# A change to a kernel

A Trainium2 kernel in raw Bass. Each change is traced through the code before it is run; then its result is given, and at the end why.

## The inputs

From the reference program:

~~~python
kernel_name = 'mk_gnn_preln_d4_gnn_r32_be0a08'
~~~

The reference program's inputs, by name, type and shape:

~~~text
x: float32 [3125, 128]
src: int32 [103125]
dst: int32 [103125]
edge_attr_64: float32 [103125, 64]
edge_type_16: int32 [103125]
edge_weight1: float32 [103125, 1]
node_type_8: int32 [3125]
node_vec1: float32 [3125, 1]
L0_gnn_msg_W1: float32 [256, 128]
L0_gnn_msg_b1: float32 [128]
L0_gnn_msg_W2: float32 [128, 128]
L0_gnn_msg_b2: float32 [128]
L0_gnn_upd_W1: float32 [256, 128]
L0_gnn_upd_b1: float32 [128]
L0_gnn_upd_W2: float32 [128, 128]
L0_gnn_upd_b2: float32 [128]
L0_gnn_att_W1: float32 [256, 128]
L0_gnn_att_b1: float32 [128]
L0_gnn_att_W2: float32 [128, 1]
L0_gnn_att_b2: float32 [1]
L0_gnn_glb_W: float32 [128, 128]
L0_gnn_glb_b: float32 [128]
L1_gnn_eps: float32 []
L1_gnn_W1: float32 [128, 128]
L1_gnn_b1: float32 [128]
L1_gnn_gamma: float32 [128]
L1_gnn_beta: float32 [128]
L1_gnn_W2: float32 [128, 128]
L1_gnn_b2: float32 [128]
L2_gnn_type_emb: float32 [8, 128]
L2_gnn_Wk: float32 [256, 128]
L2_gnn_Wq: float32 [256, 128]
L2_gnn_Wv: float32 [256, 128]
L2_gnn_rel_scale: float32 [16, 8]
L2_gnn_Wo: float32 [128, 128]
L2_gnn_bo: float32 [128]
L2_gnn_Wskip: float32 [256, 128]
L2_gnn_gamma: float32 [128]
L2_gnn_beta: float32 [128]
L3_gnn_Wq: float32 [128, 128]
L3_gnn_bq: float32 [128]
L3_gnn_Wk: float32 [128, 128]
L3_gnn_bk: float32 [128]
L3_gnn_Wv: float32 [128, 128]
L3_gnn_bv: float32 [128]
L3_gnn_We: float32 [64, 8]
L3_gnn_be: float32 [8]
L3_gnn_Wc1: float32 [1, 32]
L3_gnn_bc1: float32 [32]
L3_gnn_Wc2: float32 [32, 8]
L3_gnn_bc2: float32 [8]
L3_gnn_Wd1: float32 [1, 16]
L3_gnn_bd1: float32 [16]
L3_gnn_Wd2: float32 [16, 8]
L3_gnn_bd2: float32 [8]
L3_gnn_Wo: float32 [128, 128]
L3_gnn_bo: float32 [128]
L3_gnn_gamma: float32 [128]
L3_gnn_beta: float32 [128]
~~~

## The kernel

This version passes the check below. Parts that the changes do not touch are left out, as marked.

~~~python
import numpy as np
import concourse.bass as bass
from concourse import mybir
from contextlib import ExitStack
f32 = mybir.dt.float32
i32 = mybir.dt.int32
bf16 = mybir.dt.bfloat16
ALU = mybir.AluOpType
ACT = mybir.ActivationFunctionType
AX = mybir.AxisListType
P = 128
N = 3125
E = 103125
F = 128
NB = -(-N // P)
# ... lines 16 to 23 left out
ds = bass.ds
# ... lines 25 to 37 left out
    def sem(self, name):
        self.sems.append(self.nc.alloc_semaphore(name=name))
        return self.sems[-1]
# ... lines 41 to 55 left out
    k["before"] = top.sb("before", [P, P])
# ... lines 57 to 144 left out
class EdgeTerms:
# ... lines 146 to 190 left out
        for to, source in jobs:
# ... lines 192 to 227 left out
    def begin_vector(self, dve):
        nc = self.nc
        dve.sem_inc(self.hots, 2)
# ... lines 231 to 241 left out
    def begin_tensor(self, pe):
        pe.sem_inc(self.turned, 2)
        pe.sem_inc(self.done, 2)
# ... lines 245 to 263 left out
    def begin_scalar(self, act):
        act.sem_inc(self.moved, 2)
        act.sem_inc(self.hidden, 2)
# ... lines 267 to 278 left out
def sort_edges(nc, k, key_col, lo_col, keys, rec, chunk_block, ps, scratch, tag, a, ends, loads):
# ... lines 280 to 283 left out
    with ExitStack() as ctx:
# ... lines 285 to 293 left out
        with ExitStack() as ctx2:
# ... lines 295 to 350 left out
            def _(pe):
                for j in range(2):
                    pe.sem_inc(used[j], 1)
# ... lines 354 to 429 left out
        with ExitStack() as ctx2:
            s = Core(nc, ctx2)
            SLOTS = 4
# ... lines 433 to 437 left out
            run = s.sb("run" + tag, [P, 2, G, NB])
            junk = s.sb("junk" + tag, [P, 2, G, P])
            found = s.sb("found" + tag, [P, 2, G, NB + 2])
# ... lines 441 to 443 left out
            pos = s.sb("pos" + tag, [P, SLOTS, G], i32)
# ... lines 445 to 450 left out
            admitted = s.sem("admitted" + tag)
            sent = [[s.sem(f"sent{j}{g}" + tag) for g in range(G)] for j in range(SLOTS)]
# ... lines 453 to 477 left out
            def _(dve):
                dve.sem_inc(used, 2)
                dve.sem_inc(chosen, 2)
                nc.vector.memset(found[:, :, :, NB + 1], WHOLE)
                def ahead(i, j, n):
# ... lines 483 to 490 left out
                    for g in range(n):
                        last = nc.vector.scalar_tensor_tensor(junk[:, b, g, :], krow[:, b, g, :], key_col[:, ds(at + g, 1)], k["before"][:, :],
                                                              ALU.is_equal, ALU.mult, accum_out=found[:, b, g, NB:NB + 1])
                    last.then_inc(used, 1)
                    terms.hot_types(dve, i, j, n == G)
                def positions(i, j, n, again):
                    b = j % 2
                    if n < G:
                        nc.vector.tensor_scalar(found[:, b, 0:n, NB + 1], pad_col[:, NC - n:NC], WHOLE, None, ALU.add)
                    dve.wait_ge(looked, i * 4 + (j + 1))
                    nc.vector.tensor_tensor(found[:, b, 0:n, 0:NB], ps[:, 2 + b, 0:n * NB].rearrange("p (g t) -> p g t", g=n), hot_hi[:, b, 0:n, :], ALU.mult).then_inc(chosen, 1)
                    dve.wait_ge(chosen, i * 4 + (j + 3))
                    nc.vector.tensor_reduce(slot[:, b, 0:n], found[:, b, 0:n, :], AX.X, ALU.add).then_inc(summed, 1)
# ... lines 504 to 506 left out
                    if again:
                        for g in range(n):
                            dve.wait_ge(sent[j][g], i * 16)
                    dve.wait_ge(split, i * 8 + (2 * j + 2))
                    nc.vector.scalar_tensor_tensor(pos[:, j, 0:n], place[:, b, 0:n], NV + 1 - 1.0 / P, share[:, b, 0:n], ALU.mult, ALU.add).then_inc(placed, 1)
# ... lines 512 to 524 left out
            def _(pe):
                pe.sem_inc(added, 2)
# ... lines 527 to 531 left out
                def step(i, j, n, after):
# ... lines 533 to 543 left out
                    for g in range(n):
                        done = nc.tensor.matmul(ps[:, 2 + b, g * NB:(g + 1) * NB], hot_lo_t[:, b, g, :], run[:, b, g, :],
# ... lines 546 to 556 left out
                step(QUADS, 0, G, (QUADS, 1, False))
                step(QUADS, 1, tail, None)
            @block.scalar
            def _(act):
                act.sem_inc(kept, 2)
                def step(i, j, n, after, again):
                    b = j % 2
                    act.wait_ge(counted, i * 4 + (j + 1))
                    nc.scalar.activation(run[:, b, 0:n, :].rearrange("p g t -> p (g t)"), ps[:, 0, 0:n * NB], ACT.Copy).then_inc(copied, 1)
                    if after is not None:
                        terms.fill(act, *after)
                    if again:
                        for g in range(n):
                            act.wait_ge(sent[j][g], i * 16)
                    nc.scalar.activation(out[:, j, 0:n, 0:2], keys[:, ds(i * CH + j * G, n), :], ACT.Copy).then_inc(named, 1)
                    act.wait_ge(terms.done, i * 4 + (j + 3))
                    nc.scalar.activation(out[:, j, 0:n, 2:W_REC], ps[:, 4 + b, 0:n * 3 * H].rearrange("p (g w) -> p g w", g=n), ACT.Copy).then_inc(kept, 1)
                terms.begin_scalar(act)
                terms.fill(act, 0, 0)
                for j in range(SLOTS):
                    step(0, j, G, (0, j + 1) if j + 1 < SLOTS else (1, 0), False)
                with act.Fori(1, QUADS) as i:
                    for j in range(SLOTS):
                        step(i, j, G, (i, j + 1) if j + 1 < SLOTS else (i + 1, 0), True)
                step(QUADS, 0, G, (QUADS, 1, False), True)
                step(QUADS, 1, tail, None, True)
            @block.gpsimd
            def _(pool):
                def step(i, j, n):
                    pool.wait_ge(placed, i * 4 + (j + 1))
                    pool.wait_ge(named, i * 4 + (j + 1))
# ... lines 588 to 595 stand in the diff
                step(QUADS, 0, G)
                step(QUADS, 1, tail)
                for j in range(SLOTS):
                    for g in range(G):
                        pool.wait_ge(sent[j][g], 16 * (QUADS + (j == 0 or (j == 1 and g < tail))))
def sorted_index(nc, k, w, rec, g, a, ps):
    NT = -(-NV // P)
    T = 8
    W = rec.shape[1]
    with ExitStack() as ctx:
        c = Core(nc, ctx)
        r = c.sb("rec_in", [P, NV + 1, W])
        turned_sb = c.sb("loc_t", [P, NT, P], bf16)
        turned_src = c.sb("src_t", [P, NT, P])
        kind = c.sb("node_kind", [T, NP], i32)
        shared = c.sb("kind_hot_then_hidden", [HIDC, NP])
        kind_hot, hid = shared[0:T, :], shared
        row = c.sb("vec_row", [1, NP])
        tet = c.sb("tet_first", [P, NP])
        blk = c.sb("blk_f", [1, NV])
        first = c.sb("first_of", [P, NT])
        ids = r[:, :, :].rearrange("p v w -> p (v w)")[:, 0:NT * P].rearrange("p (t n) -> p t n", t=NT)
        lead = c.sb("lead_id", [1, 1])
        loaded, split, turned, moved, stored = c.sem("rec_loaded"), c.sem("rec_split"), c.sem("loc_turned"), c.sem("loc_moved"), c.sem("loc_stored")
        padded, kind_in, vec_in = c.sem("node_padded"), c.sem("kind_loaded"), c.sem("vec_loaded")
        hotted, tet_made, tet_kept = c.sem("kind_hot"), c.sem("tet_made"), c.sem("tet_kept")
        tet_stored = c.sem("tet_stored")
        vec_made, vec_kept, cons_out, cons_biased = c.sem("vec_made"), c.sem("vec_kept"), c.sem("cons_out"), c.sem("cons_biased")
        scaled, led, based, made, ids_stored = c.sem("blk_scaled"), c.sem("ids_led"), c.sem("ids_based"), c.sem("ids_made"), c.sem("ids_stored")
        block = ctx.enter_context(nc.Block())
        full = NV // P
# ... lines 627 to 939 left out
U = 8
# ... lines 941 to 950 left out
def attention_messages(nc, k, w, g, table, ht, ps, tag):
    with ExitStack() as ctx:
# ... lines 953 to 965 left out
        admitted, passed = c.sem("adm" + tag), c.sem("passed" + tag)
        gathered = [[c.sem(f"gat{j}{q}" + tag) for q in range(U)] for j in range(RING)]
        rows_in = [c.sem(f"rin{j}" + tag) for j in range(2)]
        hots = c.sem("hots" + tag)
        spread = c.sem("spread" + tag)
        summed, cut, dotted = c.sem("summed" + tag), c.sem("cut" + tag), c.sem("dotted" + tag)
        gated, weighted, added = c.sem("gated" + tag), c.sem("weighted" + tag), c.sem("added" + tag)
        block = ctx.enter_context(nc.Block())
        CH = RING * U
        PR = U // 2
        @block.sync
        def _(sp):
            for j in range(RING):
                sp.dma_start(idx[:, j, :], g["src"][:, j * U:(j + 1) * U]).then_inc(indexed[j], 16)
            with sp.Fori(0, LOOPS) as i:
                for j in range(RING):
                    sp.wait_ge(hots, i * RING + (j + 1))
                    sp.dma_start(rows[:, j % 2, :], g["loc_row"][ds((i * CH + j * U) * P, U * P)].rearrange("(o n) -> o n", o=1)
                                 .to_broadcast([P, U * P])).then_inc(rows_in[j % 2], 16)
                    for q in range(U):
                        sp.wait_ge(gathered[j][q], i * 16 + 16)
                    sp.sem_inc(passed, 1)
                    sp.dma_start(idx[:, j, :], g["src"][:, ds(i * CH + (CH + j * U), U)]).then_inc(indexed[j], 16)
            for j in range(RING):
                sp.wait_ge(indexed[j], 16 * (LOOPS + 1))
        @block.gpsimd
        def _(pool):
            with pool.Fori(0, LOOPS) as i:
                for j in range(RING):
                    pool.wait_ge(indexed[j], i * 16 + 16)
                    for q in range(U):
                        if q % 2 == 0:
# ... lines 998 to 1005 stand in the diff
            dve.sem_inc(dotted, CH)
            for t in range(NB):
                dve.wait_ge(row_made, t + 1)
                nc.vector.tensor_tensor(here[:, t, :], ps[:, t % 7, 0:2 * F], w["bias0"][:, :], ALU.add).then_inc(row_kept, 1)
            def hot_nodes(i, j):
                dve.wait_ge(rows_in[j % 2], i * (RING // 2 * 16) + (j // 2 * 16 + 16))
                dve.wait_ge(spread, i * (RING * PR) + (j * PR))
                for at in range(0, U * P, 2 * P):
                    last = nc.vector.tensor_scalar(hot_t[:, j % 2, at:at + 2 * P], rows[:, j % 2, at:at + 2 * P], k["part"][:, 0:1], None, ALU.is_equal)
                last.then_inc(hots, 1)
            def dot_att(i, j, m):
                dve.wait_ge(summed, i * (RING * PR) + (j * PR + m + 1))
                if m == 0:
                    dve.wait_ge(gated, i * RING + (j + 1))
                for q in (2 * m, 2 * m + 1):
                    nc.vector.scalar_tensor_tensor(prod[:, j % 2, q, :], there[:, j, q, F:2 * F], 0.0, w["att_w2"][:, :],
                                                   ALU.max, ALU.mult, accum_out=dot[:, j % 2, q:q + 1]).then_inc(dotted, 1)
            def weigh(i, j, m):
                if m == 0:
                    dve.wait_ge(gated, i * RING + (j + 3))
                    dve.wait_ge(added, i * CH + (j * U + U))
                for q in (2 * m, 2 * m + 1):
                    nc.vector.tensor_scalar(hot_s[:, j % 2, q, :], k["iota"][:, :], g["loc"][:, ds(i * CH + (j * U + q), 1)],
                                            att[:, j % 2, q:q + 1], ALU.is_equal, ALU.mult).then_inc(weighted, 1)
            def combine(i, j, before, after):
                for m in range(PR):
                    if before is not None:
                        weigh(*before, m)
                    for q in (2 * m, 2 * m + 1):
                        dve.wait_ge(gathered[j][q], i * 16 + 16)
# ... lines 1036 to 1056 left out
        def _(act):
            act.sem_inc(cut, RING * PR)
            act.sem_inc(gated, 2)
# ... lines 1060 to 1068 left out
        def _(pe):
            pe.sem_inc(spread, 2 * PR)
            pe.sem_inc(added, 2 * U)
# ... lines 1072 to 1111 left out
def collect(nc, k, ps, acc_t, sums, n_sums, tag, scale=None):
    with ExitStack() as ctx:
# ... lines 1114 to 1118 left out
        def _(dve):
            if n_sums:
                nc.vector.tensor_copy(sums[:, :], wide(ps)[:, NP:NP + n_sums]).then_inc(out, 1)
            else:
                dve.sem_inc(out, 1)
# ... lines 1124 to 1170 left out
class PlaceChunks:
    def __init__(self, nc, k, c, order):
# ... lines 1173 to 1189 left out
        self.sent = c.sem("chunks_sent")
# ... lines 1191 to 1199 left out
        for row, to in ((self.g["src_row"], self.rows[:, :, 0:P]), (self.g["loc_row"], self.near[:, :, :])):
# ... lines 1201 to 1236 left out
    def send(self, pool):
# ... lines 1238 to 1240 left out
        for t in range(TILES1):
            self.nc.gpsimd.indirect_dma_start(self.order.table, bass.IndirectOffsetOnAxis(self.place[:, t:t + 1], 0),
                                              self.rows[:, t, :], None).then_inc(self.sent, 16)
        pool.wait_ge(self.sent, 16 * TILES1)
# ... lines 1245 to 1265 left out
        which, first, count = self.part(n)
# ... lines 1267 to 1273 left out
        which, first, count = self.part(n)
        to = (self.order.src, self.order.loc)[which]
# ... lines 1276 to 1402 left out
TABLES = 4
# ... lines 1404 to 1407 left out
def neighbour_adds(nc, k, order, rows, sums, dense, ps, tag):
    with ExitStack() as ctx:
# ... lines 1410 to 1434 left out
        admitted = c.sem("admitted" + tag)
        sent = [c.sem(f"sent{t}" + tag) for t in range(TABLES)]
# ... lines 1437 to 1453 left out
        def _(dve):
# ... lines 1455 to 1476 left out
            def place(i, h, first):
                dve.wait_ge(shifted, half(i, h, 1) + 1)
                if not first:
                    for t in range(TABLES):
                        dve.wait_ge(sent[t], half(i, h, 16 * QUADS) - 16 * QUADS)
# ... lines 1482 to 1527 left out
        def _(act):
# ... lines 1529 to 1542 left out
            def take(i, h, q, first):
                act.wait_ge(summed, quad(i, h, q + 1))
                if not first:
                    for t in range(TABLES):
                        act.wait_ge(sent[t], i * (32 * QUADS) + 16 * (h * QUADS + q - 2 * QUADS + 1))
# ... lines 1548 to 1646 left out
        def _(pool):
# ... lines 1648 to 1652 left out
            def step(i, h, first):
                pool.wait_ge(placed, half(i, h, 1) + 1)
                for q in range(QUADS):
                    pool.wait_ge(made, quad(i, h, q + 1))
                    for t in range(TABLES):
                        if not (first and h == 0 and q == 0):
                            pool.wait_ge(sent[t], i * (32 * QUADS) + 16 * (h * QUADS + q))
                        pool.sem_inc(admitted, 1)
                        nc.gpsimd.indirect_dma_start(sums[t], bass.IndirectOffsetOnAxis(idx[:, h, 4 * q + t:4 * q + t + 1], 0),
                                                     out[:, h, 4 * q + t, :], None, compute_op=ALU.add).then_inc(sent[t], 16)
# ... lines 1663 to 1667 left out
            for t in range(TABLES):
                pool.wait_ge(sent[t], 32 * QUADS * GROUPS)
# ... lines 1670 to 1778 left out
def edge_products(nc, k, g, table, wide_row, here, width, got, spool, ps, tag, terms=None):
    with ExitStack() as ctx:
# ... lines 1781 to 1787 left out
        indexed, admitted, hots, spread = c.sem("indexed" + tag), c.sem("adm" + tag), c.sem("hots" + tag), c.sem("spread" + tag)
        multiplied, summed = c.sem("multiplied" + tag), c.sem("headed" + tag)
        gathered = [[c.sem(f"gat{j}{q}" + tag) for q in range(U)] for j in range(2)]
# ... lines 1791 to 1809 left out
        def _(act):
            if spool is not None:
                with act.Fori(0, ITERS) as i:
                    for j in range(2):
                        for q in range(U):
                            act.wait_ge(gathered[j][q], i * 16 + 16)
                        act.dma_start(spool[:, ds(i * CH + j * U, U), :], there[:, j, :, F:wide_row]).then_inc(spooled[j], 16)
# ... lines 1817 to 1819 left out
        def _(pool):
            def gather(i, j, again):
                pool.wait_ge(indexed, i * 2 + (j + 1))
                if again and spool is not None:
                    pool.wait_ge(spooled[j], i * 16)
                for q in range(U):
                    if q % 2 == 0:
                        pool.wait_ge(multiplied, i * (2 * PR) + (j * PR + q // 2 + 1))
                        pool.sem_inc(admitted, 1)
                    nc.gpsimd.indirect_dma_start(there[:, j, q, :], None, table,
                                                 bass.IndirectOffsetOnAxis(idx[:, j, q:q + 1], 0)).then_inc(gathered[j][q], 16)
# ... lines 1831 to 1836 left out
        def _(dve):
            dve.sem_inc(hots, 2)
            dve.sem_inc(multiplied, 2 * PR)
# ... lines 1840 to 1845 left out
            def combine(i, j):
# ... lines 1847 to 1851 left out
                for m in range(PR):
                    for q in (2 * m, 2 * m + 1):
                        dve.wait_ge(gathered[j][q], i * 16 + 16)
# ... lines 1855 to 1874 left out
        def _(pe):
            pe.sem_inc(spread, 2 * PR)
# ... lines 1877 to 1892 left out
def hgt_pass(nc, k, g, table, query, rec, low, ps):
    tag = "2"
    GROUPS = RING * LOOPS
    with ExitStack() as ctx:
# ... lines 1897 to 1910 left out
        found = c.sb("found_most" + tag, [P, 2])
# ... lines 1912 to 1917 left out
        admitted, landed, hots, spread = c.sem("adm" + tag), c.sem("landed" + tag), c.sem("hots" + tag), c.sem("spread" + tag)
# ... lines 1919 to 1923 left out
        gathered = [[c.sem(f"fetched{j}_{q}_" + tag) for q in range(U)] for j in range(RING)]
        indexed = [c.sem(f"indexed{j}" + tag) for j in range(RING)]
        rows_in = [c.sem(f"rin{j}" + tag) for j in range(2)]
        rel_in = [c.sem(f"rel_in{j}" + tag) for j in range(2)]
        block = ctx.enter_context(nc.Block())
        CH = RING * U
        HALF = U // 2
        records = rec.rearrange("(p v) w -> p v w", p=P)[:, :, 2 + 2 * H:2 + 3 * H]
        @block.sync
        def _(sp):
            for j in range(RING):
                sp.dma_start(idx[:, j, :], g["src"][:, j * U:(j + 1) * U]).then_inc(indexed[j], 16)
            with sp.Fori(0, LOOPS) as i:
                for j in range(RING):
                    sp.wait_ge(hots, i * RING + (j + 1))
                    sp.dma_start(rows[:, j % 2, :], g["loc_row"][ds((i * CH + j * U) * P, U * P)].rearrange("(o n) -> o n", o=1)
                                 .to_broadcast([P, U * P])).then_inc(rows_in[j % 2], 16)
                    sp.wait_ge(scaled, i * RING + (j + 1))
                    sp.dma_start(rel[:, j % 2, :, :], records[:, ds(i * CH + j * U, U), :]).then_inc(rel_in[j % 2], 16)
                    for q in range(U):
                        sp.wait_ge(gathered[j][q], i * 16 + 16)
                    sp.sem_inc(landed, 1)
                    sp.dma_start(idx[:, j, :], g["src"][:, ds(i * CH + (CH + j * U), U)]).then_inc(indexed[j], 16)
            for j in range(2):
                sp.wait_ge(rel_in[j], 16 * LOOPS * RING // 2)
            for j in range(RING):
                sp.wait_ge(indexed[j], 16 * (LOOPS + 1))
        @block.gpsimd
        def _(pool):
            with pool.Fori(0, LOOPS) as i:
                for j in range(RING):
                    pool.wait_ge(indexed[j], i * 16 + 16)
# ... lines 1956 to 1963 stand in the diff
            dve.sem_inc(scaled, 2)
            dve.sem_inc(placed, RING * PIECES)
            nc.vector.memset(shift[:, :], FAR).then_inc(prepared, 1)
            nc.vector.memset(low[:, :], FAR).then_inc(prepared, 1)
            nc.vector.tensor_scalar(empty[:, :], g["loc"][:, :], 0.0, -FAR, ALU.is_lt, ALU.mult).then_inc(prepared, 1)
            nc.vector.tensor_copy(begun[:, :], g["block"][:, :].rearrange("o (n u) -> o n u", u=U)[:, :, 0]).then_inc(prepared, 1)
            for t in range(NB):
                dve.wait_ge(row_made, t + 1)
                nc.vector.tensor_copy(here[:, t, :], ps[:, t % 7, 0:F]).then_inc(row_kept, 1)
            dve.wait_ge(starts, 1)
            nc.vector.tensor_copy(begun_all[:, :], ps[:, WORK, 0:GROUPS]).then_inc(prepared, 1)
            dve.wait_ge(prepared, 5)
            nc.vector.tensor_tensor(passed[:, :, :], k["iota"][:, None, 0:NB].to_broadcast([P, GROUPS, NB]),
                                    begun_all[:, :].rearrange("p (n o) -> p n o", o=1).to_broadcast([P, GROUPS, NB]), ALU.is_lt).then_inc(prepared, 1)
            dve.wait_ge(prepared, 6)
            nc.vector.tensor_scalar(passed[:, :, :], passed[:, :, :], 2 * FAR, FAR, ALU.mult, ALU.subtract).then_inc(prepared, 1)
            dve.wait_ge(prepared, 7)
            def targets(i, j):
                dve.wait_ge(rows_in[j % 2], i * (RING // 2 * 16) + (j // 2 * 16 + 16))
                for at in range(0, U * P, PIECE * P):
                    last = nc.vector.tensor_scalar(hot_t[:, j % 2, at:at + PIECE * P], rows[:, j % 2, at:at + PIECE * P], k["part"][:, 0:1], None, ALU.is_equal)
                last.then_inc(hots, 1)
            def product(i, j, h):
                for q in range(h * HALF, (h + 1) * HALF):
                    dve.wait_ge(gathered[j][q], i * 16 + 16)
                dve.wait_ge(spread, i * (2 * RING) + (2 * j + h + 1))
                nc.vector.tensor_tensor(prod[:, j % 2, h * HALF:(h + 1) * HALF, :], there[:, j, h * HALF:(h + 1) * HALF, 0:F],
                                        ps[:, WORK, :].rearrange("p (q f) -> p q f", q=HALF), ALU.mult).then_inc(multiplied, 1)
            def logits(i, j, first):
                at = i * CH + j * U
                b = j % 2
# ... lines 1995 to 2012 left out
            def running(i, j, first):
                b = j % 2
                dve.wait_ge(turned, i * RING + (j + 1))
                nc.vector.tensor_reduce(found[:, b:b + 1], ps[:, WORK, 0:P], AX.X, ALU.max).then_inc(reduced, 1)
# ... lines 2017 to 2019 left out
                nc.vector.scalar_tensor_tensor(shift[:, b:b + 1], found[:, b:b + 1], -1.0, shift[:, 1 - b:2 - b], ALU.mult, ALU.min).then_inc(shifted, 1)
# ... lines 2021 to 2228 left out
SEGS = P // H
SEGC = NV // SEGS
SEGE = SEGC * P
BIG = 1.5e38
def edge_scores(nc, k, g, table, rec, gid, here, run, most, total, spool, ps):
    WIDTH = F + H
    with ExitStack() as ctx:
# ... lines 2236 to 2261 left out
        whole, has, early, pos, hot_seg = run["whole"], run["has"], run["early"], run["pos"], run["hot_seg"]
        order = c.sb("block_order", [1, NV], i32)
        ordered, indexed, admitted = c.sem("blocks_ordered"), c.sem("indexed3"), c.sem("adm3")
        hots, spread, multiplied, reduced = c.sem("hots3"), c.sem("spread3p"), c.sem("multiplied3"), c.sem("headed3")
        added, scaled, scored, flipped = c.sem("term_added3"), c.sem("cons_scaled3"), c.sem("scored3"), c.sem("flipped3")
        gathered = [[c.sem(f"gat3{j}{q}") for q in range(U)] for j in range(RING)]
        rows_in = [c.sem(f"rin3{j}") for j in range(2)]
        terms_in = [c.sem(f"terms_in3{j}") for j in range(2)]
        compared, opened, led, topped = c.sem("ids_compared"), c.sem("gate_opened"), c.sem("run_led"), c.sem("run_topped")
        lowered, gapped, faded, lifted = c.sem("whole_lowered"), c.sem("gap_made"), c.sem("fade_made"), c.sem("gaps_lifted")
        based, summed, laid_out = c.sem("sum_based"), c.sem("run_summed"), c.sem("run_laid")
        turned_back = c.sem("run_turned")
        stored = [c.sem(f"run_stored{n}") for n in range(2)]
        ids_in, ranked = c.sem("ids_in"), c.sem("last_ranked")
        block = ctx.enter_context(nc.Block())
        PR = U // 2
        CC = RING // 2
        records = rec.rearrange("(p v) w -> p v w", p=P)[:, 0:NV, 2:2 + 2 * H].rearrange("p (s c) w -> p c s w", s=SEGS)
        loc_rows = g["loc_row"].rearrange("(s c p) -> c s p", s=SEGS, p=P)
        src = g["src"][:, 0:NV].rearrange("p (s c) -> p c s", s=SEGS)
        @block.sync
        def _(sp):
            with sp.Fori(0, LOOPS) as i:
                for j in range(RING):
                    half = slice(j % 2 * U, (j % 2 + 1) * U)
                    sp.wait_ge(hots, i * RING + (j + 1))
                    sp.dma_start(rows[:, j % 2, :].rearrange("q (s p) -> q s p", p=P),
                                 loc_rows[ds(i * CC + j // 2, 1), half, :].to_broadcast([P, U, P])).then_inc(rows_in[j % 2], 16)
                    sp.wait_ge(scored, i * RING + (j + 1))
                    sp.dma_start(term[:, j % 2, :, :], records[:, ds(i * CC + j // 2, 1), half, :].rearrange("p o s w -> p (o s) w")).then_inc(terms_in[j % 2], 16)
            for j in range(2):
                sp.wait_ge(terms_in[j], 16 * SEGC)
        @block.gpsimd
        def _(pool):
            with pool.Fori(0, LOOPS) as i:
                for j in range(RING):
                    pool.wait_ge(indexed, i * RING + (j + 1))
# ... lines 2299 to 2306 stand in the diff
            dve.sem_inc(scored, 2)
            dve.sem_inc(multiplied, RING * PR)
            for j in range(RING):
                nc.vector.tensor_copy(idx[:, j, :], src[:, j // 2, j % 2 * U:(j % 2 + 1) * U]).then_inc(indexed, 1)
            nc.vector.tensor_copy(order[:, :].rearrange("o (c s) -> o c s", s=SEGS), g["block"][:, :].rearrange("o (s c) -> o c s", s=SEGS)).then_inc(ordered, 1)
            nc.vector.tensor_copy(here[:, :, F:WIDTH], g["cons"][:, :, :]).then_inc(ordered, 1)
            nc.vector.tensor_scalar(ends[:, :], k["iota"][:, 0:SEGS], 1.0, float(SEGC), ALU.add, ALU.mult).then_inc(ordered, 1)
            dve.wait_ge(ordered, 3)
            nc.vector.memset(most[:, 1, P:P + 1], -BIG)
            nc.vector.memset(total[:, 1, P:P + 1], 0.0)
            nc.vector.memset(whole[:, :], BIG)
            nc.vector.scalar_tensor_tensor(rank[:, :], g["count"][:, :], -1.0, g["begin"][:, :], ALU.add, ALU.add).then_inc(ranked, 1)
            nc.vector.tensor_scalar(has[:, :], g["count"][:, :], 0.0, None, ALU.is_gt)
            dve.wait_ge(ranked, 1)
            nc.vector.tensor_scalar(rank_i[:, :], rank[:, :], 0.0, None, ALU.max).then_inc(ranked, 1)
            dve.wait_ge(ranked, 2)
            nc.vector.tensor_scalar(place[:, :], rank_i[:, :], P - 1, None, ALU.bitwise_and).then_inc(ranked, 1)
            nc.vector.tensor_scalar(chunk[:, :], rank_i[:, :], 7, None, ALU.arith_shift_right).then_inc(ranked, 1)
            dve.wait_ge(ranked, 4)
            nc.vector.tensor_tensor(reach[:, :, :], chunk[:, :].rearrange("p (t o) -> p t o", o=1).to_broadcast([P, NB, SEGS]),
                                    ends[:, None, :].to_broadcast([P, NB, SEGS]), ALU.is_ge).then_inc(ranked, 1)
            dve.wait_ge(ranked, 5)
            nc.vector.tensor_reduce(seg[:, :], reach[:, :, :], AX.X, ALU.add).then_inc(ranked, 1)
            dve.wait_ge(ranked, 6)
            nc.vector.tensor_tensor(hot_seg[:, :, :], seg[:, :].rearrange("p (t o) -> p t o", o=1).to_broadcast([P, NB, SEGS]),
                                    k["iota"][:, None, 0:SEGS].to_broadcast([P, NB, SEGS]), ALU.is_equal)
            nc.vector.scalar_tensor_tensor(rank[:, :], seg[:, :], -float(SEGE), g["begin"][:, :], ALU.mult, ALU.add).then_inc(ranked, 1)
            nc.vector.scalar_tensor_tensor(chunk_f[:, :], seg[:, :], -float(SEGC), chunk[:, :], ALU.mult, ALU.add).then_inc(ranked, 1)
            dve.wait_ge(ranked, 8)
            nc.vector.tensor_scalar(early[:, :], rank[:, :], 0.0, None, ALU.is_lt).then_inc(ranked, 1)
            nc.vector.scalar_tensor_tensor(seg_at[:, :], chunk_f[:, :], float(P), place[:, :], ALU.mult, ALU.add).then_inc(ranked, 1)
            dve.wait_ge(ranked, 10)
            nc.vector.tensor_scalar(early[:, :], early[:, :], 2 * BIG, BIG, ALU.mult, ALU.subtract).then_inc(ranked, 1)
            nc.vector.scalar_tensor_tensor(pos[:, :], seg_at[:, :], float(SEGS), seg[:, :], ALU.mult, ALU.add).then_inc(ranked, 1)
# ... lines 2341 to 2369 left out
            def combine(i, j, more, fold=None):
                b = j % 2
                for m in range(PR):
                    for q in (2 * m, 2 * m + 1):
                        dve.wait_ge(gathered[j][q], i * 16 + 16)
# ... lines 2375 to 2414 left out
        def _(act):
            for s in range(SEGS):
                act.dma_start(ids[s * H:(s + 1) * H, :], gid[s * SEGE:(s + 1) * SEGE + 1].rearrange("(o n) -> o n", o=1).to_broadcast([H, SEGE + 1])).then_inc(ids_in, 16)
            def fold(i, n, again):
# ... lines 2419 to 2429 left out
                act.dma_start(spool[ds(t * (P * SEGS), P * SEGS), :].rearrange("(p s) w -> p s w", s=SEGS), laid[:, n, :, :]).then_inc(stored[n], 16)
# ... lines 2431 to 2438 left out
        def _(pe):
            pe.sem_inc(spread, 2 * PR)
            pe.sem_inc(flipped, 2)
            pe.sem_inc(turned_back, 2)
# ... lines 2443 to 2496 left out
            flip(LOOPS - 1, 1)
            turn_back(LOOPS - 1, 1)
def last_stage(nc, k, w, run, spool, ht, xt, out, ps):
    LAST = N - (NB - 1) * P
    VALS = 2 * H
    with ExitStack() as ctx:
        c = Core(nc, ctx)
        found_rows = c.sb("run_found", [P, NB, VALS])
        v_rows = c.sb("v_rows", [P, NB, F])
        cen_h = c.sb("cen_h", [P, NP])
        fin = c.sb("fin_t", [P, NP])
        wide_row = c.sb("out_rows_then_picked", [P, 2, NB * H * SEGS])
        orow = wide_row[:, 0, :].rearrange("p (t f) -> p t f", f=F)
        picked = wide_row
        carried_in = c.sb("carried_in", [P, 2, NB, H])
        wo_t = c.sb("wo_turned", [F, F])
        wo_c = c.sb("wo_centred", [F, F])
        line = c.sb("end_line", [1, 3, P])
        run_m = c.sb("end_most", [1, P + 1])
        run_s = c.sb("end_total", [1, P + 1])
        part = c.sb("end_parts", [1, 2, P])
        joint = c.sb("joint_most", [P, NB, H])
        scale = c.sb("joint_scale", [P, 2, NB, H])
        mass = c.sb("mass", [P, NB, H])
        inv = c.sb("mass_inv", [P, NB, H])
        agg = c.sb("agg3", [P, 2, 4, F])
        agg_t = c.sb("agg_t3", [P, 2, 512])
        cen = c.sb("cen_last", [P, len(SPANS), 512])
        sq = c.sb("sq_last", [P, 2, 512])
        root = c.sb("root_last", [4, 2, P])
        turned, weight_kept, weight_made = c.sem("wo_turned"), c.sem("wo_kept"), c.sem("wo_centred")
        v_made, v_kept, moved, cen_made, cen_kept = c.sem("v_made"), c.sem("v_kept"), c.sem("h_moved"), c.sem("hc_made"), c.sem("hc_kept")
        ends_turned, line_step, lifted, spread = c.sem("ends_turned"), c.sem("line_steps"), c.sem("line_lifted"), c.sem("carry_spread")
        found, node_step, node_lifted, massed = c.sem("runs_found"), c.sem("node_steps"), c.sem("node_lifted"), c.sem("massed")
        weighed, agg_turned, agg_kept, projected = c.sem("weighed3"), c.sem("agg_turned3"), c.sem("agg_kept3"), c.sem("projected3")
        centred, squared, var_ready, rooted = c.sem("centred_last"), c.sem("squared_last"), c.sem("var_last"), c.sem("rooted_last")
        inverted, returned, normed, finished = c.sem("inverted_last"), c.sem("returned_last"), c.sem("normed_last"), c.sem("finished_last")
        out_turned, out_kept, stored = c.sem("out_turned3"), c.sem("out_kept3"), c.sem("out_stored")
        block = ctx.enter_context(nc.Block())
        SP = len(SPANS)
        blocks = [range(a // P, b // P) for a, b in SPANS]
# ... lines 2538 to 2543 stand in the diff
        def _(pe):
            for n, col in enumerate((run["most"], run["whole"], run["total"])):
                last = nc.tensor.transpose(ps[0:1, 7, n * P:(n + 1) * P], col, k["ident"][:, :])
            last.then_inc(ends_turned, 1)
            nc.tensor.transpose(ps[:, 6, 128:256], w["l3_Wo"][:, :], k["ident"][:, :]).then_inc(turned, 1)
            pe.wait_ge(weight_kept, 1)
            nc.tensor.matmul(ps[:, 6, 256:384], wo_t[:, :], k["centre"][:, :], start=True, stop=True).then_inc(weight_made, 1)
            for s in range(SP):
                if s == SP - 1:
                    pe.wait_ge(weight_kept, 2)
                for n, t in enumerate(blocks[s]):
                    last = nc.tensor.matmul(ps[:, s, n * P:(n + 1) * P], ht[:, t * P:(t + 1) * P], w["l3_Wv"][:, :], start=True, stop=True,
                                            skip_group_check=True)
                last.then_inc(v_made, 1)
            pe.wait_ge(line_step, 10)
            nc.tensor.matmul(ps[:, 7, 0:P], k["ones"][0:1, :], run_m[:, 0:P], start=True, stop=True, skip_group_check=True)
            nc.tensor.matmul(ps[:, 7, P:2 * P], k["ones"][0:1, :], run_s[:, 0:P], start=True, stop=True, skip_group_check=True).then_inc(spread, 1)
            pe.wait_ge(moved, 1)
            for s, (a, b) in enumerate(SPANS):
                pe.wait_ge(v_kept, s + 1)
                nc.tensor.matmul(ps[:, s, 0:b - a], k["centre"][:, :], fin[:, a:b], start=True, stop=True, skip_group_check=True).then_inc(cen_made, 1)
            for n in range(SP + 4):
                if n < SP:
                    pe.wait_ge(weighed, n + 1)
                    pe.wait_ge(cen_kept, n + 1)
                    for q in range(len(blocks[n])):
                        last = nc.tensor.transpose(ps[:, n, q * P:(q + 1) * P], agg[:, n % 2, q, :], k["ident"][:, :])
                    last.then_inc(agg_turned, 1)
                if 0 <= n - 1 < SP:
                    s, size = n - 1, len(blocks[n - 1]) * P
                    pe.wait_ge(agg_kept, s + 1)
                    nc.tensor.matmul(ps[:, s, 0:size], wo_c[:, :], agg_t[:, s % 2, 0:size], start=True, stop=True, skip_group_check=True).then_inc(projected, 1)
# ... lines 2576 to 2596 left out
        def _(dve):
            nc.vector.tensor_scalar(fin[:, :], ht[:, :], w["l3_bo"][:, 0:1], None, ALU.add).then_inc(moved, 1)
            dve.wait_ge(ends_turned, 1)
            for n in range(3):
                nc.vector.tensor_copy(line[:, n, :].rearrange("o (h s) -> o s h", h=H), ps[0:1, 7, n * P:(n + 1) * P].rearrange("o (s h) -> o s h", h=H)).then_inc(line_step, 1)
            nc.vector.memset(run_m[:, 0:1], -BIG).then_inc(line_step, 1)
            nc.vector.memset(run_s[:, 0:1], 0.0).then_inc(line_step, 1)
            dve.wait_ge(line_step, 5)
            nc.vector.tensor_tensor_scan(run_m[:, 1:P + 1], line[:, 1, :], line[:, 0, :], -BIG, ALU.min, ALU.max).then_inc(line_step, 1)
            dve.wait_ge(line_step, 6)
            nc.vector.tensor_tensor(part[:, 0, :], line[:, 0, :], run_m[:, 1:P + 1], ALU.subtract).then_inc(line_step, 1)
            nc.vector.tensor_tensor(part[:, 1, :], line[:, 1, :], run_m[:, 0:P], ALU.min).then_inc(line_step, 1)
            dve.wait_ge(line_step, 8)
            nc.vector.tensor_tensor(part[:, 1, :], part[:, 1, :], run_m[:, 1:P + 1], ALU.subtract).then_inc(line_step, 1)
            for s, (a, b) in enumerate(SPANS):
                dve.wait_ge(v_made, s + 1)
                many = len(blocks[s])
                nc.vector.tensor_tensor(v_rows[:, blocks[s][0]:blocks[s][0] + many, :], ps[:, s, 0:b - a].rearrange("p (t f) -> p t f", f=F),
                                        w["l3_bv"][:, None, :].to_broadcast([P, many, F]), ALU.add).then_inc(v_kept, 1)
                if s == 0:
                    dve.wait_ge(lifted, 1)
                    nc.vector.tensor_tensor(line[:, 0, :], line[:, 2, :], part[:, 0, :], ALU.mult).then_inc(massed, 1)
                    dve.wait_ge(massed, 1)
                    nc.vector.tensor_tensor_scan(run_s[:, 1:P + 1], part[:, 1, :], line[:, 0, :], 0.0, ALU.mult, ALU.add).then_inc(line_step, 1)
            nc.vector.tensor_scalar(xt[:, :], xt[:, :], w["l3_beta"][:, 0:1], None, ALU.add)
            dve.wait_ge(spread, 1)
            for n in range(2):
                nc.vector.tensor_tensor(picked[:, n, :].rearrange("p (t h s) -> p t h s", t=NB, h=H),
                                        run["hot_seg"][:, :, None, :].to_broadcast([P, NB, H, SEGS]),
                                        ps[:, 7, n * P:(n + 1) * P].rearrange("p (o h s) -> p o h s", o=1, h=H).to_broadcast([P, NB, H, SEGS]), ALU.mult).then_inc(node_step, 1)
            for n in range(2):
                dve.wait_ge(node_step, n + 1)
                nc.vector.tensor_reduce(carried_in[:, n, :, :], picked[:, n, :].rearrange("p (t h s) -> p t h s", t=NB, h=H), AX.X, ALU.add).then_inc(node_step, 1)
            dve.wait_ge(node_step, 3)
            nc.vector.tensor_tensor(carried_in[:, 0, :, :], carried_in[:, 0, :, :],
                                    run["early"][:, :].rearrange("p (t o) -> p t o", o=1).to_broadcast([P, NB, H]), ALU.min).then_inc(node_step, 1)
            dve.wait_ge(node_step, 5)
            dve.wait_ge(found, 16 * NB)
            nc.vector.tensor_tensor(joint[:, :, :], found_rows[:, :, 0:H], carried_in[:, 0, :, :], ALU.max).then_inc(node_step, 1)
            dve.wait_ge(node_step, 6)
            nc.vector.tensor_tensor(scale[:, 0, :, :], found_rows[:, :, 0:H], joint[:, :, :], ALU.subtract).then_inc(node_step, 1)
            nc.vector.tensor_tensor(scale[:, 1, :, :], carried_in[:, 0, :, :], joint[:, :, :], ALU.subtract).then_inc(node_step, 1)
            dve.wait_ge(node_lifted, 1)
            nc.vector.tensor_tensor(mass[:, :, :], found_rows[:, :, H:VALS], scale[:, 0, :, :], ALU.mult).then_inc(node_step, 1)
            nc.vector.tensor_tensor(inv[:, :, :], carried_in[:, 1, :, :], scale[:, 1, :, :], ALU.mult).then_inc(node_step, 1)
            dve.wait_ge(node_step, 10)
            nc.vector.tensor_tensor(mass[:, :, :], mass[:, :, :], inv[:, :, :], ALU.add).then_inc(node_step, 1)
            dve.wait_ge(node_step, 11)
            nc.vector.tensor_scalar(inv[:, :, :], mass[:, :, :], 0.5, None, ALU.max).then_inc(node_step, 1)
            dve.wait_ge(node_step, 12)
            nc.vector.reciprocal(inv[:, :, :], inv[:, :, :]).then_inc(node_step, 1)
            nc.vector.tensor_tensor(mass[:, :, :], mass[:, :, :], run["has"][:, :].rearrange("p (t o) -> p t o", o=1).to_broadcast([P, NB, H]), ALU.mult).then_inc(node_step, 1)
            dve.wait_ge(node_step, 14)
            nc.vector.tensor_tensor(mass[:, :, :], mass[:, :, :], inv[:, :, :], ALU.mult).then_inc(node_step, 1)
            dve.wait_ge(node_step, 15)
            for n in range(SP + 4):
                if n < SP:
                    many, at = len(blocks[n]), blocks[n][0]
                    if n >= 2:
                        dve.wait_ge(agg_turned, n - 1)
                    nc.vector.tensor_tensor(agg[:, n % 2, 0:many, :].rearrange("p t (h d) -> p (t h) d", h=H),
                                            v_rows[:, at:at + many, :].rearrange("p t (h d) -> p (t h) d", h=H),
                                            mass[:, at:at + many, :].rearrange("p t (h o) -> p (t h) o", o=1).to_broadcast([P, many * H, DH]), ALU.mult).then_inc(weighed, 1)
                if 0 <= n - 2 < SP:
                    s = n - 2
                    a, b = SPANS[s]
                    dve.wait_ge(projected, s + 1)
                    nc.vector.tensor_tensor(cen[:, s, 0:b - a], ps[:, s, 0:b - a], cen_h[:, a:b], ALU.add).then_inc(centred, 1)
                if 0 <= n - 3 < SP:
                    s = n - 3
                    dve.wait_ge(rooted, s + 1)
                    nc.vector.reciprocal(root[:, s % 2, :], root[:, s % 2, :]).then_inc(inverted, 1)
# ... lines 2669 to 2676 left out
        def _(act):
# ... lines 2678 to 2686 left out
            act.wait_ge(node_step, 8)
            nc.scalar.activation(scale[:, :, :, :], scale[:, :, :, :], ACT.Exp).then_inc(node_lifted, 1)
# ... lines 2689 to 2719 left out
def layer3(nc, k, w, g, rec, table, xt, out, ps):
    with ExitStack() as ctx:
        c = Core(nc, ctx)
        ht = c.sb("ht3", [P, NP])
        spool = c.dram("run_spool", [SEGC * P * SEGS, 2 * H])
        run = {"pos": c.sb("run_pos", [P, NB], i32), "hot_seg": c.sb("hot_seg", [P, NB, SEGS]), "early": c.sb("early", [P, NB]),
# ... lines 2726 to 2729 left out
        with ExitStack() as rctx:
# ... lines 2731 to 2733 left out
            edge_scores(nc, k, g, table, rec, g["ids"], here, run, most, total, spool, ps)
        ends = {"most": most[:, 1, P:P + 1], "total": total[:, 1, P:P + 1], "whole": run["whole"][:, :],
                "pos": run["pos"], "hot_seg": run["hot_seg"], "early": run["early"], "has": run["has"]}
        last_stage(nc, k, w, ends, spool, ht, xt, out, ps)
# ... lines 2738 to 2803 left out
~~~

## The check

Each version is built for the chip and then run in the instruction-level simulator with its race detector on. The run must end, and the outputs must be finite and agree with the reference within bounds. A version can fail by a data race, a semaphore race, a deadlock, NaN or inf, wrong values, a read of memory that it has not written, or a refusal by the build. The simulator fills memory that was never written with NaN and refuses most reads of bytes that still belong to an earlier tile.

## Change 1, to the kernel above

~~~diff
--- before.py
+++ after.py
@@ -588,8 +588,11 @@
                     pool.wait_ge(kept, i * 4 + (j + 3))
                     pool.sem_inc(admitted, 1)
                     for g in range(n):
+                        if g >= 2:
+                            pool.wait_ge(sent[j][g - 2], i * 16 + 16)
                         nc.gpsimd.indirect_dma_start(rec, bass.IndirectOffsetOnAxis(pos[:, j, g:g + 1], 0),
                                                      out[:, j, g, :], None).then_inc(sent[j][g], 16)
+                    pool.wait_ge(sent[j][n - 2], i * 16 + 16)
                 with pool.Fori(0, QUADS) as i:
                     for j in range(SLOTS):
                         step(i, j, G)
@@ -998,8 +1001,13 @@
                             pool.wait_ge(cut, i * RING * PR + (j * PR + q // 2 + 1))
                         pool.wait_ge(dotted, i * CH + (j * U + q + 1))
                         pool.sem_inc(admitted, 1)
+                        if q >= 2:
+                            pool.wait_ge(gathered[j][q - 2], i * 16 + 16)
+                        elif q == 1 and j:
+                            pool.wait_ge(gathered[j - 1][U - 1], i * 16 + 16)
                         nc.gpsimd.indirect_dma_start(there[:, j, q, :], None, table,
                                                      bass.IndirectOffsetOnAxis(idx[:, j, q:q + 1], 0)).then_inc(gathered[j][q], 16)
+                    pool.wait_ge(gathered[j][U - 2], i * 16 + 16)
         @block.vector
         def _(dve):
             dve.sem_inc(hots, 2)
@@ -1956,8 +1964,13 @@
                     pool.wait_ge(placed, i * (RING * PIECES) + ((j + 1) * PIECES))
                     pool.sem_inc(admitted, 1)
                     for q in range(U):
+                        if q >= 2:
+                            pool.wait_ge(gathered[j][q - 2], i * 16 + 16)
+                        elif q == 1 and j:
+                            pool.wait_ge(gathered[j - 1][U - 1], i * 16 + 16)
                         nc.gpsimd.indirect_dma_start(there[:, j, q, :], None, table,
                                                      bass.IndirectOffsetOnAxis(idx[:, j, q:q + 1], 0)).then_inc(gathered[j][q], 16)
+                    pool.wait_ge(gathered[j][U - 2], i * 16 + 16)
         @block.vector
         def _(dve):
             dve.sem_inc(hots, 2)
@@ -2299,8 +2312,13 @@
                     pool.wait_ge(multiplied, i * (RING * PR) + (j * PR + PR))
                     pool.sem_inc(admitted, 1)
                     for q in range(U):
+                        if q >= 2:
+                            pool.wait_ge(gathered[j][q - 2], i * 16 + 16)
+                        elif q == 1 and j:
+                            pool.wait_ge(gathered[j - 1][U - 1], i * 16 + 16)
                         nc.gpsimd.indirect_dma_start(there[:, j, q, :], None, table,
                                                      bass.IndirectOffsetOnAxis(idx[:, j, q:q + 1], 0)).then_inc(gathered[j][q], 16)
+                    pool.wait_ge(gathered[j][U - 2], i * 16 + 16)
         @block.vector
         def _(dve):
             dve.sem_inc(hots, 2)
@@ -2538,6 +2556,8 @@
         @block.gpsimd
         def _(pool):
             for t in range(NB):
+                if t >= 2:
+                    pool.wait_ge(found, 16 * (t - 1))
                 nc.gpsimd.indirect_dma_start(found_rows[:, t, :], None, spool, bass.IndirectOffsetOnAxis(run["pos"][:, t:t + 1], 0)).then_inc(found, 16)
             pool.wait_ge(found, 16 * NB)
         @block.tensor
~~~

### Trace

1. The diff, in order.
   - Record scatter in `sort_edges`: the Pool `step` adds waits on `sent[j][g - 2]` for `g >= 2`, plus one on `sent[j][n - 2]` after the loop.
   - `attention_messages`: Pool waits on `gathered[j][q - 2]`, on `gathered[j - 1][U - 1]` at `q == 1`, and on `gathered[j][U - 2]` after the group.
   - `hgt_pass`: the same three waits.
   - `edge_scores`: the same three waits.
   - `last_stage`: before gather `t >= 2`, `pool.wait_ge(found, 16 * (t - 1))`. All 25 gathers increment the one semaphore `found`.
   No buffer, bank, shape or operand changes; only waits on the Pool queue are added.

2. Scatter, first trip. With i = 0, j = 0, the g = 2 wait is `sent[0][0] >= 16`. The scatter with g = 0 was issued two lines before, with `.then_inc(sent[j][g], 16)`. Each (j, g) pair has its own semaphore, so the value 16 can only come from that one DMA. At i = 1 the target is 32, and the second increment of `sent[0][0]` is issued in this same step, before the wait. After the group, `sent[j][n - 2]` names g = n - 2, also issued in this step. The static calls `step(QUADS, 0, G)` and `step(QUADS, 1, tail)` give 16·QUADS + 16. For j = 0 and 1 there have been QUADS loop trips plus this one, so the count fits, and it agrees with the closing wait `16 * (QUADS + (j == 0 or ...))`.

3. Could `n - 2` go negative in the tail? With `tail == 1` it would be -1, naming `sent[1][G - 1]` at a target it would never reach. The definitions of `G`, `tail` and `NC` are left out. The printed bounds hint at them: E = 103125 is 805.7 chunks of 128, so 806. If G = 4, 806 = 50·16 + 4 + 2 gives tail = 2. Index 0 is legal in that case. This is an estimate, so no fault is claimed here.

4. Can the new scatter waits close a cycle? The act and vector sides wait with `again` on `sent[j][g] >= i * 16`, which is completion of the former trip. Pool now waits only for DMAs already issued, and a DMA depends on no later engine instruction. No cycle forms. The same waits in act and dve stay valid because completion does not depend on them.

5. `attention_messages`, U = 8. At i = 0, j = 0: q = 0 and q = 1 issue without a new wait (`elif q == 1 and j` is false for j = 0). q = 2 waits for `gathered[0][0] >= 16`, and q = 7 waits for `gathered[0][5]`. The group ends with `gathered[0][6] >= 16`, leaving q = 7 in flight. At j = 1, q = 1 waits for `gathered[0][7] >= 16`, issued in the previous group of the same i. For a middle i = 5 the targets are 96, and each semaphore has been issued six increments by then. At j = 0 of a later trip, `gathered[RING - 1][7]` is not waited on at q = 1, which only leaves one more gather in flight. sp and dve already wait on these same per-slot semaphores at `i * 16 + 16`.

6. Is a second increment of one `gathered[j][q]` possible while an earlier one is pending? `pool.wait_ge(indexed[j], i * 16 + 16)` requires the index reload, which sp issues only after waiting on `gathered[j][q]` for all q. So each holds one DMA in flight, and the reload does not need anything behind the added waits. Neither ambiguity nor a hang arises.

7. `hgt_pass`. The same reload order is printed: sp waits on all `gathered[j][q]`, then reloads `idx[:, j, :]`, and Pool waits on `indexed[j]`. sp waits first on `hots` and `scaled`, which dve produces from gathers already issued. The added waits need only gather completions. They close by the separate semaphore for each (j, q).

8. `edge_scores`. `gathered` is again one semaphore per (j, q). Pool waits on `multiplied` before reissuing the slot, and `multiplied` follows dve's `gathered[j][q] >= i * 16 + 16` in `combine`. Its exact increment lines are left out, but the new waits ask only for the DMA just issued at that count. Targets: i = 0 gives 16, i = 1 gives 32, each reachable.

9. `last_stage`, NB = 25. By hand: t = 0 issues gather 0 and t = 1 issues gather 1, both `.then_inc(found, 16)`. At t = 2 Pool waits `found >= 16`, with up to 32 increments in flight from two DMAs. Which increments satisfy 16? Gather 0's, or gather 1's if it finishes first, or a mix of engine completions from each.

10. Does anything order gather 0's completion before gather 1's? Both go out on the Pool queue, but the Trainium skill's DMA page says DMAs through the same engine or queue are not ordered in completion, and that two DMAs in flight sharing one semaphore let a wait for 16·(k+1) pass before DMA k has landed. No line waits between gathers 0 and 1. So the wait can be met by different increments.

11. Middle and last. At t = 12, twelve gathers are issued (192) and the wait is 176; any one of the outstanding gathers can be the missing one. At t = 24, the wait is 368 of 384 issued. Only `pool.wait_ge(found, 16 * NB)` = 400 and dve's `found, 16 * NB` are waits for the full issued total, where every increment is needed. The former code had only such total waits on `found`.

12. Is data harmed? Each gather writes its own `found_rows[:, t, :]`, and readers wait for 400. No bytes are reused behind the partial wait, so values stay right and no data race appears. Nor is there a hang: at t the target 16(t - 1) is below the 16t issued. The defect is in the semaphore itself: the partial wait does not identify which DMA it stands for, on any schedule.

13. Do printed lines elsewhere do this safely? `chunks_sent` is waited on only at `16 * TILES1`, the total. `neighbour_adds` uses `sent[t]` per table, with a wait for the previous add before the next. The scatters and gathers hold a semaphore per slot. The new `found` wait is the only printed place that takes a partial count with two DMAs outstanding.

14. Weighing. The first four hunks close by per-slot semaphores. Deadlock at the tail remains only an unlikely reading of hidden constants. The `found` wait at t = 2 can be met by gather 0 or gather 1 whatever the schedule, and the race detector checks semaphores. The forecast is a semaphore race in `last_stage`. Some doubt remains over whether the detector objects to a partial wait that guards no data.

Verdict before the run: it fails with a semaphore race (chance of passing: 23 in 100).

### Result

The version failed with a semaphore race.

~~~text
SemaphoreRace: Pool (I-19067) waits for semaphore $122 runs_found >= 16, which can be met by Pool (I-19061) (incremented it to 16) and also by Pool (I-19064) (incremented it to 32): on hardware the wait may pass after either.
~~~

## Trying a fix

Step 10 found it: I-19067 is the added wait at `t = 2`; I-19061 and I-19064 are gathers 0 and 1, both incrementing `runs_found`. One semaphore per gather in flight keeps the two-gather bound. The other four hunks already have that.

~~~diff
--- before.py
+++ after.py
@@ -2546,5 +2546,6 @@
         v_made, v_kept, moved, cen_made, cen_kept = c.sem("v_made"), c.sem("v_kept"), c.sem("h_moved"), c.sem("hc_made"), c.sem("hc_kept")
         ends_turned, line_step, lifted, spread = c.sem("ends_turned"), c.sem("line_steps"), c.sem("line_lifted"), c.sem("carry_spread")
-        found, node_step, node_lifted, massed = c.sem("runs_found"), c.sem("node_steps"), c.sem("node_lifted"), c.sem("massed")
+        found = [c.sem(f"runs_found{n}") for n in range(2)]
+        node_step, node_lifted, massed = c.sem("node_steps"), c.sem("node_lifted"), c.sem("massed")
         weighed, agg_turned, agg_kept, projected = c.sem("weighed3"), c.sem("agg_turned3"), c.sem("agg_kept3"), c.sem("projected3")
         centred, squared, var_ready, rooted = c.sem("centred_last"), c.sem("squared_last"), c.sem("var_last"), c.sem("rooted_last")
@@ -2558,7 +2559,8 @@
             for t in range(NB):
                 if t >= 2:
-                    pool.wait_ge(found, 16 * (t - 1))
-                nc.gpsimd.indirect_dma_start(found_rows[:, t, :], None, spool, bass.IndirectOffsetOnAxis(run["pos"][:, t:t + 1], 0)).then_inc(found, 16)
-            pool.wait_ge(found, 16 * NB)
+                    pool.wait_ge(found[t % 2], 16 * (t // 2))
+                nc.gpsimd.indirect_dma_start(found_rows[:, t, :], None, spool, bass.IndirectOffsetOnAxis(run["pos"][:, t:t + 1], 0)).then_inc(found[t % 2], 16)
+            for n in range(2):
+                pool.wait_ge(found[n], 16 * ((NB + 1 - n) // 2))
         @block.tensor
         def _(pe):
@@ -2652,5 +2654,6 @@
                                     run["early"][:, :].rearrange("p (t o) -> p t o", o=1).to_broadcast([P, NB, H]), ALU.min).then_inc(node_step, 1)
             dve.wait_ge(node_step, 5)
-            dve.wait_ge(found, 16 * NB)
+            for n in range(2):
+                dve.wait_ge(found[n], 16 * ((NB + 1 - n) // 2))
             nc.vector.tensor_tensor(joint[:, :, :], found_rows[:, :, 0:H], carried_in[:, 0, :, :], ALU.max).then_inc(node_step, 1)
             dve.wait_ge(node_step, 6)
~~~

Before gather t, Pool waits for gather t - 2 on `found[t % 2]`, so each semaphore has one gather in flight. With NB = 25 the thirteen even gathers give 208 and the twelve odd ones 192, which are the closing targets. The risks are one more semaphore, a left-out use of `found` as a single semaphore, and a later fault hidden by this one. The per-slot waits in the other hunks look sound, so a pass is likely. Chance of passing: 89 in 100.

The patched version passed the check.

The run confirms that the patched version passes with all five hunks in place; it was not run on a chip. The patch cures the fault: each `found[t % 2]` has one gather outstanding, and at t = 24 the target 192 is the full count of the twelve even gathers before it. It gives up no part of the change and still allows two gathers in flight. No run tested the first four hunks alone.

## Why change 1 failed

A wait for a count is sound when every increment that it did not count is ordered after the wait, or after the increments that it did count. Here the gather issued just before the wait is ordered after neither. The message names the two gathers that can meet the wait, and the Trainium skill's DMA page supports it: two DMAs in flight on one semaphore can fill each other's count. Before the change, `found` was waited on only at 16 * NB = 400, the total, which needs every increment.

On a chip the pacing could slip, but each gather writes its own `found_rows[:, t, :]` and the reader waits for all 400, so the code points to a checker-only failure (not run).

The trace in hindsight. Steps 9 and 10 decided it, and the counts of step 11 hold: 176 of 192 at t = 12, 368 of 384 at t = 24, and 400 in total. One clause of step 6 is false: the index reload does need gathers behind added waits, since sp waits for `gathered[j][7]`, which Pool issues after its wait on `gathered[j][5]`. No hang follows, because the added waits need only gathers already issued. Step 3 rested on left-out definitions of `G` and `tail`; step 8 leaned on left-out increments of `multiplied`. Step 7 has dve produce `hots` from gathers, but the printed `targets` waits for `rows_in`; the increments of `scaled` are left out. The result settles step 14's doubt: the checker does object to a partial wait that guards no data. The patched version keeps the first four hunks unchanged and passes, so the hang that step 3 considered for `tail == 1` does not occur.

To carry over. When a change adds a wait for a partial count on a DMA semaphore, list the increments that the target does not count. Each must be ordered after the wait, or after the increments that the target counts. If one is ordered after neither, the wait can be met by the wrong DMA, and the check fails it even if no data depends on it.
